# A change to a kernel

A Trainium2 kernel in raw Bass. Each change is traced through the code before it is run; then its result is given, and at the end why.

## The inputs

From the reference program:

~~~python
kernel_name = 'mk_cond_resid_d2_seqx_r2_80887e'
_drawn_inputs = setup_inputs
def setup_inputs(seed: int=0):
    np.random.seed(seed)
    _w = jnp.asarray
    def _rec_inputs():
        import jax
        import jax.numpy as jnp
        _rk = jax.random.key(seed)
        x = 0.5 + 0.2887 * jax.random.normal(jax.random.fold_in(_rk, 1), (2, 2048, 512), jnp.float32)
        _lenS = 2048 - jax.random.randint(jax.random.fold_in(_rk, 7), (2,), 0, max(1, 2048 // 4) + 1, jnp.int32)
        _lenS2 = 2048 - jax.random.randint(jax.random.fold_in(_rk, 8), (2,), 0, max(1, 2048 // 4) + 1, jnp.int32)
        condB_zX = jax.random.uniform(jax.random.fold_in(_rk, 11), (2,), jnp.float32, 0.0, 0.983423)
        condB_zY = jax.random.uniform(jax.random.fold_in(_rk, 12), (2,), jnp.float32, 0.0, 0.979075)
        condB_zR = jax.random.uniform(jax.random.fold_in(_rk, 13), (2,), jnp.float32, 0.0, 0.9968)
        itok_B_0_2 = jax.random.randint(jax.random.fold_in(_rk, 14), (2,), 0, 3, jnp.int32)
        return (x, condB_zX, condB_zY, condB_zR, itok_B_0_2)
    x, condB_zX, condB_zY, condB_zR, itok_B_0_2 = _rec_inputs()
    def _L0_cond_setup():
        import jax, jax.numpy as jnp
        import numpy as np
        key = jax.random.key(seed)
        k1, k2, k3, k4 = jax.random.split(key, 4)
        B, H, W = (64, 512, 512)
        return {'y': jax.random.uniform(k1, (B, H, W), dtype=jnp.float32), 'zX': jax.random.uniform(k2, (B, 1), dtype=jnp.float32), 'zY': jax.random.uniform(k3, (B, 1), dtype=jnp.float32), 'zR': jax.random.uniform(k4, (B, 1), dtype=jnp.float32), 'dx': 1, 'dy': 1}
    _L0_cond_all = _L0_cond_setup()
    _L0_cond_in = {k: v for k, v in _L0_cond_all.items() if k in ()}
    del _L0_cond_all
    def _L1_cond_setup():
        import jax, jax.numpy as jnp
        import numpy as np
        NEG_INF = -1e+30
        key = jax.random.key(seed)
        k1, k2, k3, k4, k5 = jax.random.split(key, 5)
        B, S, D, A = (16, 512, 512, 128)
        hidden = jax.random.normal(k1, (B, S, D), dtype=jnp.float32)
        W1 = jax.random.normal(k2, (D, A), dtype=jnp.float32) / np.sqrt(D)
        b1 = jax.random.normal(k3, (A,), dtype=jnp.float32) * 0.01
        v = jax.random.normal(k4, (A,), dtype=jnp.float32) / np.sqrt(A)
        prompt_type_ids = jax.random.randint(k5, (B,), 0, 3, dtype=jnp.int32)
        return {'hidden': hidden, 'W1': W1, 'b1': b1, 'v': v, 'prompt_type_ids': prompt_type_ids}
    _L1_cond_all = _L1_cond_setup()
    _L1_cond_in = {k: v for k, v in _L1_cond_all.items() if k in ('W1', 'b1', 'v')}
    del _L1_cond_all
    return {'x': x, 'condB_zX': condB_zX, 'condB_zY': condB_zY, 'condB_zR': condB_zR, 'itok_B_0_2': itok_B_0_2, 'L1_cond_W1': _L1_cond_in['W1'], 'L1_cond_b1': _L1_cond_in['b1'], 'L1_cond_v': _L1_cond_in['v']}
def setup_inputs(seed=0):
    import zlib
    import numpy as np
    out = dict(_drawn_inputs(seed))
    spreads = {}
    factors = {}
    for name, (base, spread) in spreads.items():
        noise = np.random.default_rng([zlib.crc32(name.encode()), seed]).standard_normal(out[name].shape)
        drawn = base * np.exp(spread * noise) if base else spread * noise
        out[name] = jnp.asarray(drawn.astype(out[name].dtype))
    for name, factor in factors.items():
        out[name] = (out[name] * factor).astype(out[name].dtype)
    return out
~~~

## The kernel

This version passes the check below. Parts that the changes do not touch are left out, as marked.

~~~python
from contextlib import ExitStack
import concourse.bass as bass
from concourse import mybir
NB = 2
S = 2048
D = 512
A = 128
P = 128
DC = D // P
R = P - 2
KG = 8
GB = 4
FULL = 2 * KG
REST = S - FULL * R
HALF = P // 2
PAIRS = NB * KG + 1
LAST = NB * FULL
TILES = LAST + 1
BIG = 1.0e30
V_MAX = 20.0
CLAMP = 80.0
XS = 4
OS = 7
WARM = 17
ORDER = (0, 2, 1, 3)
def build(nc, x, zX, zY, zR, itok, W1, b1, v, out):
    f32, i32 = mybir.dt.float32, mybir.dt.int32
    ALU, ACT = mybir.AluOpType, mybir.ActivationFunctionType
    ctx = ExitStack()
    with ctx:
        def sb(name, shape, dt=f32):
            return ctx.enter_context(nc.sbuf_tensor(name, shape, dt))
        def pb(name, shape):
            return ctx.enter_context(nc.psum_tensor(name, shape, f32))
        def sem(name):
            return ctx.enter_context(nc.semaphore(name))
        X1 = sb("X1", [P, TILES, D])
# ... lines 38 to 41 left out
        x1T = sb("x1T", [P, 2, DC, GB * P])
        outs = sb("outs", [P, OS, D])
        hT = sb("hT", [A, GB * P])
        M4 = sb("M4", [P, 2, GB, P])
        ident = sb("ident", [P, P])
        offd = sb("offd", [P, P])
        tri = sb("tri", [P, 3, P])
        maskT = sb("maskT", [P, 2, P])
        triC = sb("triC", [P, 2, P])
        onesC = sb("onesC", [P, 3, P])
        scl = sb("scl", [P, 2])
        bia = sb("bia", [P, 2])
        W1s = sb("W1s", [P, DC, A])
        b1s = sb("b1s", [A, 1])
        vs = sb("vs", [A, 1])
        vabs = sb("vabs", [A, 1])
# ... lines 58 to 60 left out
        one = sb("one", [P, 1])
        spare = sb("spare", [P, 1])
        cnti = sb("cnti", [P, FULL + 2], i32)
        cnt = sb("cnt", [P, FULL + 2])
        e = sb("e", [P, TILES])
        cs = sb("cs", [P, NB, FULL + 1])
        lc = sb("lc", [P, TILES])
        fac = sb("fac", [P, TILES])
# ... lines 69 to 75 left out
        fast = sb("fast", [P, NB])
# ... lines 77 to 79 left out
        XT = xs[:, :, :, :].rearrange("p a b d -> p (a b d)")
# ... lines 81 to 91 left out
        xps = pb("xps", [P, 2, D])
        tps = [pb(f"tps{k}", [P, D]) for k in range(2)]
        U = [pb(f"U{k}", [P, D]) for k in range(2)]
        hps = pb("hps", [P, D])
        sps = pb("sps", [P, D])
        LC = 64
# ... lines 98 to 103 left out
        s_msk = sem("s_msk")
# ... lines 105 to 107 left out
        s_v1 = sem("s_v1")
        s_bia = sem("s_bia")
# ... lines 110 to 114 left out
        s_ev = sem("s_ev")
        s_x1 = sem("s_x1")
        s_T = sem("s_T")
        s_xT = sem("s_xT")
        s_h = sem("s_h")
        s_hT = sem("s_hT")
        s_s = sem("s_s")
        s_e = sem("s_e")
        s_M = sem("s_M")
        s_cs = sem("s_cs")
        s_L = sem("s_L")
        s_lc = sem("s_lc")
        s_f = sem("s_f")
        s_c = sem("s_c")
        s_U = sem("s_U")
        s_o = sem("s_o")
# ... lines 131 to 142 left out
        def group(k):
            return (LAST,) if k == KG else tuple(range(GB * k, GB * k + GB))
        def in_order(j):
            return LAST if j == LAST else GB * (j // GB) + ORDER[j % GB]
        def place(i):
            k, b = divmod(i, GB)
            return b // 2, R * (2 * k + b % 2)
# ... lines 150 to 160 left out
        def _(sp):
            def load(p):
                to = xin[:, p % XS, :, :]
                if p >= XS:
                    sp.wait_ge(s_sq, p - XS + 1)
                    sp.wait_ge(s_xs, p - XS + 1)
                    sp.wait_ge(s_A, p - XS + 1)
                if p == PAIRS - 1:
                    for n in range(NB):
                        at = HALF * n
                        sp.dma_start(to[at:at + REST + 1, 0, :], x[n, S - REST - 1:S, :]).then_inc(s_x[p % XS][0], 16)
                        sp.dma_start(to[at + REST + 1:at + REST + 2, 0, :], x[n, S - 2:S - 1, :]).then_inc(s_x[p % XS][0], 16)
                    return
                for h, i in enumerate(tiles_of(p)):
                    n, r = place(i)
                    if r == 0:
                        sp.dma_start(to[2:P, h, :], x[n, 1:P - 1, :]).then_inc(s_x[p % XS][h], 16)
                        sp.dma_start(to[0:1, h, :], x[n, 1:2, :]).then_inc(s_x[p % XS][h], 16)
                        sp.dma_start(to[1:2, h, :], x[n, 0:1, :]).then_inc(s_x[p % XS][h], 16)
                    else:
                        sp.dma_start(to[:, h, :], x[n, r - 1:r - 1 + P, :]).then_inc(s_x[p % XS][h], 16)
            def store(j):
                i = in_order(j)
                src = outs[:, j % OS, :]
                sp.wait_ge(s_o, j + 1)
                if i == LAST:
                    for n in range(NB):
                        at = HALF * n + 1
                        sp.dma_start(out[n, S - REST:S, :], src[at:at + REST, :]).then_inc(s_store[j % OS], 16)
                else:
                    n, r = place(i)
                    sp.dma_start(out[n, r:r + R, :], src[1:R + 1, :]).then_inc(s_store[j % OS], 16)
            for p in range(XS):
                load(p)
            for k in range(KG + 1):
                for p in (2 * k + XS, 2 * k + XS + 1):
                    if p < PAIRS:
                        load(p)
                if k >= 1:
                    for m in range(GB):
                        store(GB * (k - 1) + m)
# ... lines 202 to 207 left out
        def _(act):
# ... lines 209 to 234 left out
            def keep_x1T(i):
                k = i // GB
                b = i - GB * k
                act.wait_ge(s_T, i + 1)
                if k >= 2:
                    act.wait_ge(s_h, k - 1)
                nc.scalar.activation(x1T[:, k % 2, :, b * P:(b + 1) * P],
                                     tps[i % 2][:, :].rearrange("p (c t) -> p c t", c=DC), ACT.Copy).then_inc(s_xT, 1)
            def tanh(k):
                w = P * len(group(k))
                act.wait_ge(s_h, k + 1)
                if k >= 1:
                    act.wait_ge(s_s, k)
                if k == 0:
                    act.wait_ge(s_w, 48)
                nc.scalar.activation(hT[:, 0:w], hps[:, 0:w], ACT.Tanh, bias=b1s[:, 0:1]).then_inc(s_hT, 1)
            def exp(k):
                i, w = GB * k, len(group(k))
                q = 1 if k == KG else 0
                act.wait_ge(s_s, k + 1)
                if k == 0:
                    act.wait_ge(s_bia, 2)
                nc.scalar.activation(e[:, i:i + w], sps[:, i:i + w], ACT.Exp,
                                     bias=bia[:, q:q + 1], scale=scl[:, q:q + 1]).then_inc(s_e, 1)
            def pair(p):
                if p < PAIRS:
                    x_scaled(p)
                    x_squared(p)
            pair(0)
            pair(1)
            pair(2)
            for k in range(KG + 1):
                for i in group(k):
                    keep_x1T(i)
                pair(2 * k + 3)
                tanh(k)
                pair(2 * k + 4)
                exp(k)
            act.wait_ge(s_fast, 1)
# ... lines 274 to 295 left out
        def _(pool):
            seq = [0]
            def link(ins):
                seq[0] += 1
                ins.then_inc(s_pool, 1)
                pool.wait_ge(s_pool, seq[0])
            def left_right(p):
                w = len(tiles_of(p))
                src, to = xs[:, p % 2, 0:w, :], lr[:, p % 3, 0:w, :]
                pool.wait_ge(s_xs, p + 1)
                if p >= 3:
                    pool.wait_ge(s_x1, p - 2)
                pool.tensor_tensor(to[:, :, 0:D:D - 1], src[:, :, 1:D - 1:D - 3], src[:, :, 1:D - 1:D - 3], ALU.add)
                pool.tensor_tensor(to[:, :, 1:D - 1], src[:, :, 0:D - 2], src[:, :, 2:D], ALU.add).then_inc(s_lr, 1)
            def add_lr(p):
                w = len(tiles_of(p))
                to = X1[:, 2 * p:2 * p + w, :]
                pool.wait_ge(s_ev, p + 1)
                pool.wait_ge(s_lr, p + 1)
                pool.tensor_tensor(to, to, lr[:, p % 3, 0:w, :], ALU.add).then_inc(s_x1, 1)
# ... lines 316 to 320 left out
            for side in (1, -1):
                link(pool.affine_select(out=offd[:, :], in_=offd[:, :], compare_op=ALU.not_equal, fill=1.0, base=side,
                                        pattern=[[-1, P]], channel_multiplier=1))
            pool.nop().then_inc(s_con, 1)
            def masks():
                link(pool.memset(scl[:, 0:1], 1.0))
                link(pool.affine_select(out=scl[:, 0:1], in_=scl[:, 0:1], compare_op=ALU.is_ge, fill=0.0, base=R,
                                        pattern=[[0, 1]], channel_multiplier=-1))
                link(pool.memset(scl[0:1, 0:1], 0.0))
                link(pool.memset(scl[:, 1:2], 0.0))
                for n in range(NB):
                    link(pool.memset(scl[HALF * n:HALF * n + REST, 1:2], 1.0))
                    link(pool.memset(scl[HALF * n:HALF * n + 1, 1:2], 0.0))
                    link(pool.memset(scl[HALF * n + REST:HALF * n + REST + 1, 1:2], 1.0))
                link(pool.memset(maskT[:, :, :], 1.0))
                link(pool.affine_select(out=maskT[:, 0, :], in_=maskT[:, 0, :], compare_op=ALU.is_ge, fill=0.0, base=0,
                                        pattern=[[1, P]], channel_multiplier=-1))
                link(pool.tensor_copy(maskT[:, 1, :], maskT[:, 0, :]))
                link(pool.memset(maskT[0:HALF, 1, HALF:P], 0.0))
                link(pool.tensor_copy(triC[:, :, :], maskT[:, :, :]))
                link(pool.memset(triC[0:1, :, 1:P], 0.0))
                link(pool.memset(triC[HALF:HALF + 1, 1, HALF + 1:P], 0.0))
                link(pool.tensor_copy(maskT[:, 0, 0:1], scl[:, 0:1]))
                link(pool.memset(onesC[:, :, :], 0.0))
                for q, (a, b) in enumerate(((1, P), (1, HALF), (HALF + 1, P))):
                    link(pool.tensor_copy(onesC[:, q, a:b], scl[:, 0:1].to_broadcast([P, b - a])))
                link(pool.iota(cnti[:, 0:FULL], pattern=[[R, FULL]], base=0, channel_multiplier=1))
                link(pool.iota(cnti[:, FULL:FULL + 2], pattern=[[-HALF, 2]], base=FULL * R, channel_multiplier=1))
                link(pool.tensor_copy(cnt[:, :], cnti[:, :]))
                link(pool.tensor_copy(cnt[HALF:P, FULL:FULL + 1], cnt[HALF:P, FULL + 1:FULL + 2]))
                link(pool.memset(cnt[0:1, :], 1.0))
                link(pool.memset(cs[:, :, 0:1], 0.0))
                pool.nop().then_inc(s_msk, 1)
# ... lines 354 to 356 left out
            left_right(2)
            masks()
            add_lr(1)
            for k in range(KG):
                if 2 * k + 3 < PAIRS:
                    left_right(2 * k + 3)
                add_lr(2 * k + 2)
                if 2 * k + 4 < PAIRS:
                    left_right(2 * k + 4)
                if 2 * k + 3 < PAIRS:
                    add_lr(2 * k + 3)
        @block.vector
        def _(dve):
            vec = nc.vector
            def chain(s):
                seq = [0]
                def link(ins):
                    seq[0] += 1
                    ins.then_inc(s, 1)
                    dve.wait_ge(s, seq[0])
                return link
            link = chain(s_dve)
            glink = [chain(s) for s in s_dg]
            def constants():
                dve.wait_ge(s_small, 48)
                for n in range(NB):
                    half = slice(HALF * n, HALF * (n + 1))
                    link(vec.tensor_copy(z[half, :, 2:3], z[half, :, n:n + 1]))
                link(vec.tensor_tensor(cdia[:, :], z[:, 0, :], z[:, 1, :], ALU.add))
                link(vec.scalar_tensor_tensor(out=cdia[:, :], in0=cdia[:, :], scalar=-2.0, in1=z[:, 2, :], op0=ALU.mult, op1=ALU.add))
                link(vec.tensor_scalar(cdia[:, :], cdia[:, :], 1.0, None, ALU.add))
                link(vec.tensor_scalar(nzR[:, :], z[:, 2, :], -1.0, None, ALU.mult))
                dve.wait_ge(s_con, 1)
            def tridiagonal(n):
                link(vec.tensor_scalar(tri[:, n, :], ident[:, :], cdia[:, n:n + 1], None, ALU.mult))
                vec.scalar_tensor_tensor(out=tri[:, n, :], in0=offd[:, :], scalar=z[:, 1, n:n + 1], in1=tri[:, n, :],
                                         op0=ALU.mult, op1=ALU.add).then_inc(s_tri, 1)
            def evict(p):
                w, n = len(tiles_of(p)), kind(p)
                dve.wait_ge(s_A, p + 1)
                dve.wait_ge(s_sq, p + 1)
                vec.scalar_tensor_tensor(out=X1[:, 2 * p:2 * p + w, :], in0=sq[:, p % 3, 0:w, :], scalar=nzR[:, n:n + 1],
                                         in1=xps[:, 0:w, :], op0=ALU.mult, op1=ALU.add).then_inc(s_ev, 1)
# ... lines 400 to 402 left out
            def biases():
                dve.wait_ge(s_v1, 1)
                dve.wait_ge(s_msk, 1)
                for q in range(2):
                    vec.tensor_scalar(bia[:, q:q + 1], scl[:, q:q + 1], sps[:, 511:512], -1.0, ALU.mult, ALU.mult).then_inc(s_bia, 1)
            def flags():
                dve.wait_ge(s_ti, 16)
                link(vec.tensor_copy(tf[:, :], ti[:, :]))
                link(vec.tensor_scalar(t[:, 0, :], tf[:, :], 0.0, None, ALU.is_equal))
                link(vec.tensor_scalar(t[:, 1, :], tf[:, :], 1.0, None, ALU.is_equal))
                link(vec.tensor_tensor(t[:, 2, :], t[:, 0, :], t[:, 1, :], ALU.add))
                link(vec.tensor_scalar(t[:, 2, :], t[:, 2, :], -1.0, 1.0, ALU.mult, ALU.add))
                for k, flag in enumerate((1, 0, 2)):
                    link(vec.tensor_scalar(allow[:, k, :], t[:, flag, :], -1.0, 1.0, ALU.mult, ALU.add))
                link(vec.tensor_scalar(pen[:, :, :], allow[:, :, :], BIG, -BIG, ALU.mult, ALU.add))
                link(vec.tensor_tensor(cslope[:, :], t[:, 0, :], t[:, 1, :], ALU.subtract))
                link(vec.tensor_scalar(cbase[:, :], t[:, 1, :], float(S + 1), None, ALU.mult))
                link(vec.scalar_tensor_tensor(out=cbase[:, :], in0=t[:, 2, :], scalar=float(S - 1), in1=cbase[:, :],
                                              op0=ALU.mult, op1=ALU.add))
                link(vec.tensor_scalar(fast[:, :], t[:, 0, :], 0.0, None, ALU.mult))
                link(vec.tensor_scalar(fast[:, :], fast[:, :], sps[:, 511:512], V_MAX, ALU.add, ALU.is_le))
                link(vec.tensor_tensor(fast[:, :], fast[:, :], t[:, 0, :], ALU.mult))
                vec.tensor_copy(fasti[:, :], fast[:, :]).then_inc(s_fast, 1)
            def first_carries():
                for n in range(NB):
                    i = 2 * n
                    dve.wait_ge(s_T, i + 1)
                    vec.memset(X1[0:1, i, :], 0.0).then_inc(s_c, 1)
            def carry(j):
                i = in_order(j)
                n, r = place(i)
                at, to = 0, i + 1 if i % 2 == 0 else i + GB - 1
                if r == R * (FULL - 1):
                    at, to = HALF * n, LAST
                dve.wait_ge(s_T, to + 1)
                dve.wait_ge(s_o, j + 1)
                vec.tensor_copy(X1[at:at + 1, to, :], outs[0:1, j % OS, :]).then_inc(s_c, 1)
            def weights(k):
                i, w = GB * k, len(group(k))
                dve.wait_ge(s_e, k + 1)
                if k >= 2:
                    dve.wait_ge(s_U, GB * (k - 1))
                if k == 0:
                    dve.wait_ge(s_msk, 1)
                mask = maskT[:, 1 if k == KG else 0, :].rearrange("p (o j) -> p o j", o=1).to_broadcast([P, w, P])
                each = e[:, i:i + w].rearrange("p (b o) -> p b o", o=1).to_broadcast([P, w, P])
                vec.tensor_tensor(M4[:, k % 2, 0:w, :], mask, each, ALU.mult).then_inc(s_M, 1)
                if k < KG:
                    for n in range(NB):
                        if k >= 1:
                            dve.wait_ge(s_cs, 2 * k)
                        vec.tensor_tensor_scan(cs[:, n, 2 * k + 1:2 * k + 3], one[:, 0:1].to_broadcast([P, 2]),
                                               e[:, i + 2 * n:i + 2 * n + 2], cs[:, n, 2 * k:2 * k + 1],
                                               ALU.mult, ALU.add).then_inc(s_cs, 1)
            def factors(k):
                i, w = GB * k, len(group(k))
                dve.wait_ge(s_L, k + 1)
                if k == KG:
                    vec.tensor_tensor(lc[:, i:i + 1], sps[:, LC + i:LC + i + 1], cnt[:, FULL:FULL + 1], ALU.mult).then_inc(s_lc, 1)
                else:
                    count = cnt[:, 2 * k:2 * k + 2].rearrange("p (o h) -> p o h", o=1).to_broadcast([P, NB, 2])
                    vec.tensor_tensor(lc[:, i:i + w].rearrange("p (n h) -> p n h", n=NB),
                                      sps[:, LC + i:LC + i + w].rearrange("p (n h) -> p n h", n=NB), count, ALU.mult).then_inc(s_lc, 1)
                dve.wait_ge(s_lc, k + 1)
                vec.reciprocal(fac[:, i:i + w], lc[:, i:i + w]).then_inc(s_f, 1)
            def output(j):
                i = in_order(j)
                dve.wait_ge(s_U, j + 1)
                dve.wait_ge(s_f, j // GB + 1)
                if j >= OS:
                    dve.wait_ge(s_store[j % OS], 16 * (j // OS))
                vec.scalar_tensor_tensor(out=outs[:, j % OS, :], in0=U[j % 2][:, :], scalar=fac[:, i:i + 1], in1=X1[:, i, :],
                                         op0=ALU.mult, op1=ALU.add).then_inc(s_o, 1)
                if j < LAST:
                    carry(j)
# ... lines 478 to 481 left out
            tridiagonal(2)
# ... lines 483 to 485 left out
            for k in range(KG + 1):
                j = GB * (k - 1)
                if 2 * k + 2 < PAIRS:
                    evict(2 * k + 2)
                if k == 0:
                    flags()
                    first_carries()
                else:
                    output(j)
                    output(j + 1)
                if 2 * k + 3 < PAIRS:
                    evict(2 * k + 3)
                weights(k)
                if k >= 1:
                    output(j + 2)
                    output(j + 3)
                factors(k)
            output(LAST)
# ... lines 504 to 608 left out
        def _(pe):
            mm = nc.tensor.matmul
            def stencil(p):
                n = kind(p)
                if p >= 1:
                    pe.wait_ge(s_ev, p)
                pe.wait_ge(s_tri, n + 1)
                for h, i in enumerate(tiles_of(p)):
                    x_there(pe, p, h)
                    last = mm(xps[:, h, :], tri[:, n, :], xin[:, p % XS, h, :], start=True, stop=True)
                last.then_inc(s_A, 1)
            def turn(i):
                pe.wait_ge(s_x1, i // 2 + 1)
                if i >= 2:
                    pe.wait_ge(s_xT, i - 1)
                for c in range(DC):
                    last = nc.tensor.transpose(tps[i % 2][:, c * P:(c + 1) * P], X1[:, i, c * P:(c + 1) * P], ident[:, :])
                last.then_inc(s_T, 1)
            def w1_product(k):
                w = P * len(group(k))
                pe.wait_ge(s_xT, group(k)[-1] + 1)
                if k >= 1:
                    pe.wait_ge(s_hT, k)
                else:
                    pe.wait_ge(s_w, 48)
                for c in range(DC):
                    last = mm(hps[:, 0:w], W1s[:, c, :], x1T[:, k % 2, c, 0:w], start=(c == 0), stop=(c == DC - 1))
                last.then_inc(s_h, 1)
            def scores(k):
                pe.wait_ge(s_hT, k + 1)
                if k >= 1:
                    pe.wait_ge(s_f, k)
                else:
                    pe.wait_ge(s_bia, 2)
                    pe.wait_ge(s_fast, 1)
                for b, i in enumerate(group(k)):
                    last = mm(sps[:, i:i + 1], hT[:, b * P:(b + 1) * P], vs[:, 0:1], start=True, stop=True)
                last.then_inc(s_s, 1)
            def lengths(k):
                i, w = GB * k, len(group(k))
                to = sps[:, LC + i:LC + i + w]
                pe.wait_ge(s_e, k + 1)
                pe.wait_ge(s_msk, 1)
                if k == KG:
                    pe.wait_ge(s_cs, 2 * KG)
                    mm(to, triC[:, 1, :], e[:, i:i + 1], start=True, stop=False)
                    mm(to, onesC[:, 1, :], cs[:, 0, FULL:FULL + 1], start=False, stop=False)
                    mm(to, onesC[:, 2, :], cs[:, 1, FULL:FULL + 1], start=False, stop=True).then_inc(s_L, 1)
                else:
                    pe.wait_ge(s_cs, 2 * (k + 1))
                    mm(to, triC[:, 0, :], e[:, i:i + w], start=True, stop=False)
                    mm(to, onesC[:, 0, :], cs[:, :, 2 * k:2 * k + 2], start=False, stop=True).then_inc(s_L, 1)
            def pooled(j):
                i, k = in_order(j), j // GB
                pe.wait_ge(s_M, k + 1)
                pe.wait_ge(s_c, j + 2 if j == LAST else j + 1)
                if j >= 2:
                    pe.wait_ge(s_o, j - 1)
                mm(U[j % 2][:, :], M4[:, k % 2, i - GB * k, :], X1[:, i, :], start=True, stop=True).then_inc(s_U, 1)
            pe.wait_ge(s_con, 1)
            for _ in range(WARM):
                mm(hps[:, 0:P], ident[:, :], ident[:, :], start=True, stop=True)
            stencil(0)
            stencil(1)
            pe.wait_ge(s_vabs, 1)
            pe.wait_ge(s_one, 1)
            mm(sps[:, 511:512], one[:, 0:1].to_broadcast([A, P]), vabs[:, :], start=True, stop=True).then_inc(s_v1, 1)
            for k in range(KG + 1):
                j = GB * (k - 1)
                tiles = group(k)
                for i in tiles[0:2]:
                    turn(i)
                if 2 * k + 2 < PAIRS:
                    stencil(2 * k + 2)
                for i in tiles[2:]:
                    turn(i)
# ... lines 685 to 687 left out
                w1_product(k)
                if 2 * k + 3 < PAIRS:
                    stencil(2 * k + 3)
                scores(k)
                if k >= 1:
# ... lines 693 to 695 left out
            pooled(LAST)
_INS = ["x", "condB_zX", "condB_zY", "condB_zR", "itok_B_0_2", "L1_cond_W1", "L1_cond_b1", "L1_cond_v"]
def kernel(**inputs):
# ... lines 699 to 703 left out
    for name in _INS:
        a = np.ascontiguousarray(inputs[name])
        arrays[f"in_{name}"] = a
        args.append(nc.dram_tensor(f"in_{name}", a.shape, mybir.dt.from_np(a.dtype), kind="ExternalInput").ap())
    out = nc.dram_tensor("out", (NB, S, D), mybir.dt.float32, kind="ExternalOutput").ap()
# ... lines 709 to 712 left out
~~~

## The check

Each version is built for the chip and then run in the instruction-level simulator with its race detector on. The run must end, and the outputs must be finite and agree with the reference within bounds. A version can fail by a data race, a semaphore race, a deadlock, NaN or inf, wrong values, a read of memory that it has not written, or a refusal by the build. The simulator fills memory that was never written with NaN and refuses most reads of bytes that still belong to an earlier tile.

## Change 1, to the kernel above

~~~diff
--- before.py
+++ after.py
@@ -20,9 +20,10 @@
 V_MAX = 20.0
 CLAMP = 80.0
 XS = 4
-OS = 7
+OS = 6
 WARM = 17
 ORDER = (0, 2, 1, 3)
+FILL = 8
 def build(nc, x, zX, zY, zR, itok, W1, b1, v, out):
     f32, i32 = mybir.dt.float32, mybir.dt.int32
     ALU, ACT = mybir.AluOpType, mybir.ActivationFunctionType
@@ -42,7 +43,9 @@
         x1T = sb("x1T", [P, 2, DC, GB * P])
         outs = sb("outs", [P, OS, D])
         hT = sb("hT", [A, GB * P])
+        hTz = sb("hTz", [A, P])
         M4 = sb("M4", [P, 2, GB, P])
+        Mz = sb("Mz", [P, P])
         ident = sb("ident", [P, P])
         offd = sb("offd", [P, P])
         tri = sb("tri", [P, 3, P])
@@ -64,7 +67,6 @@
         cnt = sb("cnt", [P, FULL + 2])
         e = sb("e", [P, TILES])
         cs = sb("cs", [P, NB, FULL + 1])
-        lc = sb("lc", [P, TILES])
         fac = sb("fac", [P, TILES])
         ti = sb("ti", [P, NB], i32)
         tf = sb("tf", [P, NB])
@@ -94,13 +96,14 @@
         U = [pb(f"U{k}", [P, D]) for k in range(2)]
         hps = pb("hps", [P, D])
         sps = pb("sps", [P, D])
-        LC = 64
+        LC, LN = 64, 128
         s_x = [[sem(f"s_x_slot{k}_{h}") for h in range(2)] for k in range(XS)]
         s_small = sem("s_small")
         s_ti = sem("s_ti")
         s_w = sem("s_w")
         s_one = sem("s_one")
         s_con = sem("s_con")
+        s_pat = sem("s_pat")
         s_msk = sem("s_msk")
         s_pool = sem("s_pool")
         s_tri = sem("s_tri")
@@ -118,12 +121,15 @@
         s_xT = sem("s_xT")
         s_h = sem("s_h")
         s_hT = sem("s_hT")
+        s_hz = sem("s_hz")
+        s_hzT = sem("s_hzT")
         s_s = sem("s_s")
         s_e = sem("s_e")
         s_M = sem("s_M")
         s_cs = sem("s_cs")
         s_L = sem("s_L")
         s_lc = sem("s_lc")
+        s_Lz = sem("s_Lz")
         s_f = sem("s_f")
         s_c = sem("s_c")
         s_U = sem("s_U")
@@ -141,7 +147,7 @@
         def kind(p):
             return 2 if p == PAIRS - 1 else p % 2
         def group(k):
-            return (LAST,) if k == KG else tuple(range(GB * k, GB * k + GB))
+            return tuple(range(GB * k, GB * k + GB))
         def in_order(j):
             return LAST if j == LAST else GB * (j // GB) + ORDER[j % GB]
         def place(i):
@@ -190,15 +196,16 @@
                 else:
                     n, r = place(i)
                     sp.dma_start(out[n, r:r + R, :], src[1:R + 1, :]).then_inc(s_store[j % OS], 16)
-            for p in range(XS):
+            for p in range(2 * XS):
                 load(p)
             for k in range(KG + 1):
-                for p in (2 * k + XS, 2 * k + XS + 1):
-                    if p < PAIRS:
-                        load(p)
-                if k >= 1:
-                    for m in range(GB):
-                        store(GB * (k - 1) + m)
+                j = GB * (k - 1)
+                for h in range(2):
+                    if 2 * k + 2 * XS + h < PAIRS:
+                        load(2 * k + 2 * XS + h)
+                    if k >= 1:
+                        store(j + 2 * h)
+                        store(j + 2 * h + 1)
             store(LAST)
             for q in range(OS):
                 sp.wait_ge(s_store[q], stored(q))
@@ -241,35 +248,68 @@
                 nc.scalar.activation(x1T[:, k % 2, :, b * P:(b + 1) * P],
                                      tps[i % 2][:, :].rearrange("p (c t) -> p c t", c=DC), ACT.Copy).then_inc(s_xT, 1)
             def tanh(k):
-                w = P * len(group(k))
                 act.wait_ge(s_h, k + 1)
                 if k >= 1:
                     act.wait_ge(s_s, k)
                 if k == 0:
                     act.wait_ge(s_w, 48)
-                nc.scalar.activation(hT[:, 0:w], hps[:, 0:w], ACT.Tanh, bias=b1s[:, 0:1]).then_inc(s_hT, 1)
+                nc.scalar.activation(hT[:, :], hps[:, :], ACT.Tanh, bias=b1s[:, 0:1]).then_inc(s_hT, 1)
+            def tanh_last():
+                act.wait_ge(s_hz, 1)
+                nc.scalar.activation(hTz[:, :], xps[:, 0, 0:P], ACT.Tanh, bias=b1s[:, 0:1]).then_inc(s_hzT, 1)
             def exp(k):
-                i, w = GB * k, len(group(k))
-                q = 1 if k == KG else 0
+                i = GB * k
                 act.wait_ge(s_s, k + 1)
                 if k == 0:
                     act.wait_ge(s_bia, 2)
-                nc.scalar.activation(e[:, i:i + w], sps[:, i:i + w], ACT.Exp,
-                                     bias=bia[:, q:q + 1], scale=scl[:, q:q + 1]).then_inc(s_e, 1)
+                nc.scalar.activation(e[:, i:i + GB], sps[:, i:i + GB], ACT.Exp,
+                                     bias=bia[:, 0:1], scale=scl[:, 0:1]).then_inc(s_e, 1)
+            def exp_last():
+                act.wait_ge(s_s, KG)
+                nc.scalar.activation(e[:, LAST:TILES], sps[:, LAST:TILES], ACT.Exp,
+                                     bias=bia[:, 1:2], scale=scl[:, 1:2]).then_inc(s_e, 1)
+            def weights(k):
+                act.wait_ge(s_e, k + 1)
+                if k >= 2:
+                    act.wait_ge(s_U, GB * (k - 1))
+                if k == 0:
+                    act.wait_ge(s_msk, 1)
+                for m in range(GB):
+                    i = in_order(GB * k + m)
+                    nc.scalar.activation(M4[:, k % 2, i - GB * k, :], maskT[:, 0, :], ACT.Copy, scale=e[:, i:i + 1]).then_inc(s_M, 1)
+            def weights_last():
+                act.wait_ge(s_e, KG + 1)
+                nc.scalar.activation(Mz[:, :], maskT[:, 1, :], ACT.Copy, scale=e[:, LAST:TILES]).then_inc(s_M, 1)
             def pair(p):
                 if p < PAIRS:
                     x_scaled(p)
                     x_squared(p)
-            pair(0)
-            pair(1)
-            pair(2)
-            for k in range(KG + 1):
-                for i in group(k):
-                    keep_x1T(i)
-                pair(2 * k + 3)
+            for p in range(3):
+                pair(p)
+            for i in (0, 1):
+                keep_x1T(i)
+            pair(3)
+            for i in (2, 3):
+                keep_x1T(i)
+            pair(4)
+            for k in range(KG):
+                pair(2 * k + 5)
                 tanh(k)
-                pair(2 * k + 4)
+                if k + 1 < KG:
+                    for i in group(k + 1)[0:2]:
+                        keep_x1T(i)
                 exp(k)
+                if k + 1 < KG:
+                    for i in group(k + 1)[2:4]:
+                        keep_x1T(i)
+                else:
+                    exp_last()
+                weights(k)
+                if k + 2 == KG:
+                    keep_x1T(LAST)
+                    tanh_last()
+                pair(2 * k + 6)
+            weights_last()
             act.wait_ge(s_fast, 1)
             short = [act.value_load(fasti[0:1, n:n + 1]) for n in range(NB)]
             for n in range(NB):
@@ -322,49 +362,42 @@
                 link(pool.affine_select(out=offd[:, :], in_=offd[:, :], compare_op=ALU.not_equal, fill=1.0, base=side,
                                         pattern=[[-1, P]], channel_multiplier=1))
             pool.nop().then_inc(s_con, 1)
-            def masks():
-                link(pool.memset(scl[:, 0:1], 1.0))
-                link(pool.affine_select(out=scl[:, 0:1], in_=scl[:, 0:1], compare_op=ALU.is_ge, fill=0.0, base=R,
-                                        pattern=[[0, 1]], channel_multiplier=-1))
-                link(pool.memset(scl[0:1, 0:1], 0.0))
-                link(pool.memset(scl[:, 1:2], 0.0))
-                for n in range(NB):
-                    link(pool.memset(scl[HALF * n:HALF * n + REST, 1:2], 1.0))
-                    link(pool.memset(scl[HALF * n:HALF * n + 1, 1:2], 0.0))
-                    link(pool.memset(scl[HALF * n + REST:HALF * n + REST + 1, 1:2], 1.0))
-                link(pool.memset(maskT[:, :, :], 1.0))
-                link(pool.affine_select(out=maskT[:, 0, :], in_=maskT[:, 0, :], compare_op=ALU.is_ge, fill=0.0, base=0,
+            link(pool.memset(scl[:, 0:1], 1.0))
+            link(pool.affine_select(out=scl[:, 0:1], in_=scl[:, 0:1], compare_op=ALU.is_ge, fill=0.0, base=R,
+                                    pattern=[[0, 1]], channel_multiplier=-1))
+            link(pool.memset(scl[0:1, 0:1], 0.0))
+            link(pool.memset(maskT[:, :, :], 1.0))
+            for q in range(2):
+                link(pool.affine_select(out=maskT[:, q, :], in_=maskT[:, q, :], compare_op=ALU.is_ge, fill=0.0, base=0,
                                         pattern=[[1, P]], channel_multiplier=-1))
-                link(pool.tensor_copy(maskT[:, 1, :], maskT[:, 0, :]))
-                link(pool.memset(maskT[0:HALF, 1, HALF:P], 0.0))
-                link(pool.tensor_copy(triC[:, :, :], maskT[:, :, :]))
-                link(pool.memset(triC[0:1, :, 1:P], 0.0))
-                link(pool.memset(triC[HALF:HALF + 1, 1, HALF + 1:P], 0.0))
-                link(pool.tensor_copy(maskT[:, 0, 0:1], scl[:, 0:1]))
-                link(pool.memset(onesC[:, :, :], 0.0))
-                for q, (a, b) in enumerate(((1, P), (1, HALF), (HALF + 1, P))):
-                    link(pool.tensor_copy(onesC[:, q, a:b], scl[:, 0:1].to_broadcast([P, b - a])))
-                link(pool.iota(cnti[:, 0:FULL], pattern=[[R, FULL]], base=0, channel_multiplier=1))
-                link(pool.iota(cnti[:, FULL:FULL + 2], pattern=[[-HALF, 2]], base=FULL * R, channel_multiplier=1))
-                link(pool.tensor_copy(cnt[:, :], cnti[:, :]))
-                link(pool.tensor_copy(cnt[HALF:P, FULL:FULL + 1], cnt[HALF:P, FULL + 1:FULL + 2]))
-                link(pool.memset(cnt[0:1, :], 1.0))
-                link(pool.memset(cs[:, :, 0:1], 0.0))
-                pool.nop().then_inc(s_msk, 1)
+            link(pool.iota(cnti[:, 0:FULL], pattern=[[R, FULL]], base=0, channel_multiplier=1))
+            link(pool.iota(cnti[:, FULL:FULL + 2], pattern=[[-HALF, 2]], base=FULL * R, channel_multiplier=1))
+            pool.nop().then_inc(s_pat, 1)
+            def sums(k):
+                for h in range(2):
+                    pool.wait_ge(s_e, k + 1)
+                    pool.wait_ge(s_cs, 2 * k + h + 1)
+                    q = 2 * k + h
+                    pool.tensor_tensor(cs[:, :, q + 1], cs[:, :, q], e[:, GB * k + h:GB * k + h + 3:2], ALU.add).then_inc(s_cs, 1)
             left_right(0)
             left_right(1)
             add_lr(0)
+            add_lr(1)
             left_right(2)
-            masks()
-            add_lr(1)
+            add_lr(2)
+            left_right(3)
+            left_right(4)
+            add_lr(3)
             for k in range(KG):
-                if 2 * k + 3 < PAIRS:
-                    left_right(2 * k + 3)
-                add_lr(2 * k + 2)
+                if 2 * k + 5 < PAIRS:
+                    left_right(2 * k + 5)
                 if 2 * k + 4 < PAIRS:
-                    left_right(2 * k + 4)
-                if 2 * k + 3 < PAIRS:
-                    add_lr(2 * k + 3)
+                    add_lr(2 * k + 4)
+                sums(k)
+                if 2 * k + 6 < PAIRS:
+                    left_right(2 * k + 6)
+                if 2 * k + 5 < PAIRS:
+                    add_lr(2 * k + 5)
         @block.vector
         def _(dve):
             vec = nc.vector
@@ -377,6 +410,26 @@
                 return link
             link = chain(s_dve)
             glink = [chain(s) for s in s_dg]
+            def masks():
+                dve.wait_ge(s_pat, 1)
+                link(vec.memset(scl[:, 1:2], 0.0))
+                for n in range(NB):
+                    link(vec.memset(scl[HALF * n:HALF * n + REST, 1:2], 1.0))
+                    link(vec.memset(scl[HALF * n:HALF * n + 1, 1:2], 0.0))
+                    link(vec.memset(scl[HALF * n + REST:HALF * n + REST + 1, 1:2], 1.0))
+                link(vec.memset(maskT[0:HALF, 1, HALF:P], 0.0))
+                link(vec.tensor_copy(triC[:, :, :], maskT[:, :, :]))
+                link(vec.memset(triC[0:1, :, 1:P], 0.0))
+                link(vec.memset(triC[HALF:HALF + 1, 1, HALF + 1:P], 0.0))
+                link(vec.tensor_copy(maskT[:, 0, 0:1], scl[:, 0:1]))
+                link(vec.memset(onesC[:, :, :], 0.0))
+                for q, (a, b) in enumerate(((1, P), (1, HALF), (HALF + 1, P))):
+                    link(vec.tensor_copy(onesC[:, q, a:b], scl[:, 0:1].to_broadcast([P, b - a])))
+                link(vec.tensor_copy(cnt[:, :], cnti[:, :]))
+                link(vec.tensor_copy(cnt[HALF:P, FULL:FULL + 1], cnt[HALF:P, FULL + 1:FULL + 2]))
+                link(vec.memset(cnt[0:1, :], 1.0))
+                vec.memset(cs[:, :, 0:1], 0.0).then_inc(s_cs, 1)
+                vec.nop().then_inc(s_msk, 1)
             def constants():
                 dve.wait_ge(s_small, 48)
                 for n in range(NB):
@@ -404,7 +457,7 @@
                 dve.wait_ge(s_v1, 1)
                 dve.wait_ge(s_msk, 1)
                 for q in range(2):
-                    vec.tensor_scalar(bia[:, q:q + 1], scl[:, q:q + 1], sps[:, 511:512], -1.0, ALU.mult, ALU.mult).then_inc(s_bia, 1)
+                    vec.tensor_scalar(bia[:, q:q + 1], scl[:, q:q + 1], U[0][:, 0:1], -1.0, ALU.mult, ALU.mult).then_inc(s_bia, 1)
             def flags():
                 dve.wait_ge(s_ti, 16)
                 link(vec.tensor_copy(tf[:, :], ti[:, :]))
@@ -420,7 +473,7 @@
                 link(vec.scalar_tensor_tensor(out=cbase[:, :], in0=t[:, 2, :], scalar=float(S - 1), in1=cbase[:, :],
                                               op0=ALU.mult, op1=ALU.add))
                 link(vec.tensor_scalar(fast[:, :], t[:, 0, :], 0.0, None, ALU.mult))
-                link(vec.tensor_scalar(fast[:, :], fast[:, :], sps[:, 511:512], V_MAX, ALU.add, ALU.is_le))
+                link(vec.tensor_scalar(fast[:, :], fast[:, :], U[0][:, 0:1], V_MAX, ALU.add, ALU.is_le))
                 link(vec.tensor_tensor(fast[:, :], fast[:, :], t[:, 0, :], ALU.mult))
                 vec.tensor_copy(fasti[:, :], fast[:, :]).then_inc(s_fast, 1)
             def first_carries():
@@ -434,37 +487,22 @@
                 at, to = 0, i + 1 if i % 2 == 0 else i + GB - 1
                 if r == R * (FULL - 1):
                     at, to = HALF * n, LAST
+                dve.wait_ge(s_U, j + 1)
                 dve.wait_ge(s_T, to + 1)
-                dve.wait_ge(s_o, j + 1)
-                vec.tensor_copy(X1[at:at + 1, to, :], outs[0:1, j % OS, :]).then_inc(s_c, 1)
-            def weights(k):
-                i, w = GB * k, len(group(k))
-                dve.wait_ge(s_e, k + 1)
-                if k >= 2:
-                    dve.wait_ge(s_U, GB * (k - 1))
-                if k == 0:
-                    dve.wait_ge(s_msk, 1)
-                mask = maskT[:, 1 if k == KG else 0, :].rearrange("p (o j) -> p o j", o=1).to_broadcast([P, w, P])
-                each = e[:, i:i + w].rearrange("p (b o) -> p b o", o=1).to_broadcast([P, w, P])
-                vec.tensor_tensor(M4[:, k % 2, 0:w, :], mask, each, ALU.mult).then_inc(s_M, 1)
-                if k < KG:
-                    for n in range(NB):
-                        if k >= 1:
-                            dve.wait_ge(s_cs, 2 * k)
-                        vec.tensor_tensor_scan(cs[:, n, 2 * k + 1:2 * k + 3], one[:, 0:1].to_broadcast([P, 2]),
-                                               e[:, i + 2 * n:i + 2 * n + 2], cs[:, n, 2 * k:2 * k + 1],
-                                               ALU.mult, ALU.add).then_inc(s_cs, 1)
+                vec.tensor_copy(X1[at:at + 1, to, :], U[j % 2][0:1, :]).then_inc(s_c, 1)
             def factors(k):
-                i, w = GB * k, len(group(k))
+                i = GB * k
                 dve.wait_ge(s_L, k + 1)
-                if k == KG:
-                    vec.tensor_tensor(lc[:, i:i + 1], sps[:, LC + i:LC + i + 1], cnt[:, FULL:FULL + 1], ALU.mult).then_inc(s_lc, 1)
-                else:
-                    count = cnt[:, 2 * k:2 * k + 2].rearrange("p (o h) -> p o h", o=1).to_broadcast([P, NB, 2])
-                    vec.tensor_tensor(lc[:, i:i + w].rearrange("p (n h) -> p n h", n=NB),
-                                      sps[:, LC + i:LC + i + w].rearrange("p (n h) -> p n h", n=NB), count, ALU.mult).then_inc(s_lc, 1)
+                count = cnt[:, 2 * k:2 * k + 2].rearrange("p (o h) -> p o h", o=1).to_broadcast([P, NB, 2])
+                vec.tensor_tensor(sps[:, LN + i:LN + i + GB].rearrange("p (n h) -> p n h", n=NB),
+                                  sps[:, LC + i:LC + i + GB].rearrange("p (n h) -> p n h", n=NB), count, ALU.mult).then_inc(s_lc, 1)
                 dve.wait_ge(s_lc, k + 1)
-                vec.reciprocal(fac[:, i:i + w], lc[:, i:i + w]).then_inc(s_f, 1)
+                vec.reciprocal(fac[:, i:i + GB], sps[:, LN + i:LN + i + GB]).then_inc(s_f, 1)
+            def factors_last():
+                dve.wait_ge(s_Lz, 1)
+                vec.tensor_tensor(sps[:, LN + LAST:LN + TILES], sps[:, LC + LAST:LC + TILES], cnt[:, FULL:FULL + 1], ALU.mult).then_inc(s_lc, 1)
+                dve.wait_ge(s_lc, KG + 1)
+                vec.reciprocal(fac[:, LAST:TILES], sps[:, LN + LAST:LN + TILES]).then_inc(s_f, 1)
             def output(j):
                 i = in_order(j)
                 dve.wait_ge(s_U, j + 1)
@@ -473,33 +511,38 @@
                     dve.wait_ge(s_store[j % OS], 16 * (j // OS))
                 vec.scalar_tensor_tensor(out=outs[:, j % OS, :], in0=U[j % 2][:, :], scalar=fac[:, i:i + 1], in1=X1[:, i, :],
                                          op0=ALU.mult, op1=ALU.add).then_inc(s_o, 1)
-                if j < LAST:
-                    carry(j)
+            masks()
             constants()
             tridiagonal(0)
             tridiagonal(1)
             evict(0)
-            tridiagonal(2)
             absolute()
             evict(1)
             biases()
-            for k in range(KG + 1):
+            evict(2)
+            flags()
+            evict(3)
+            first_carries()
+            tridiagonal(2)
+            for k in range(KG):
                 j = GB * (k - 1)
-                if 2 * k + 2 < PAIRS:
-                    evict(2 * k + 2)
-                if k == 0:
-                    flags()
-                    first_carries()
-                else:
-                    output(j)
-                    output(j + 1)
-                if 2 * k + 3 < PAIRS:
-                    evict(2 * k + 3)
-                weights(k)
+                if 2 * k + 4 < PAIRS:
+                    evict(2 * k + 4)
                 if k >= 1:
-                    output(j + 2)
-                    output(j + 3)
+                    for m in (0, 1):
+                        carry(j + m)
+                        output(j + m)
+                if 2 * k + 5 < PAIRS:
+                    evict(2 * k + 5)
+                if k >= 1:
+                    for m in (2, 3):
+                        carry(j + m)
+                        output(j + m)
                 factors(k)
+            factors_last()
+            for j in range(GB * (KG - 1), LAST):
+                carry(j)
+                output(j)
             output(LAST)
             def general(n):
                 lk = glink[n]
@@ -625,75 +668,101 @@
                     last = nc.tensor.transpose(tps[i % 2][:, c * P:(c + 1) * P], X1[:, i, c * P:(c + 1) * P], ident[:, :])
                 last.then_inc(s_T, 1)
             def w1_product(k):
-                w = P * len(group(k))
-                pe.wait_ge(s_xT, group(k)[-1] + 1)
+                pe.wait_ge(s_xT, GB * k + GB)
                 if k >= 1:
                     pe.wait_ge(s_hT, k)
                 else:
                     pe.wait_ge(s_w, 48)
                 for c in range(DC):
-                    last = mm(hps[:, 0:w], W1s[:, c, :], x1T[:, k % 2, c, 0:w], start=(c == 0), stop=(c == DC - 1))
+                    last = mm(hps[:, :], W1s[:, c, :], x1T[:, k % 2, c, :], start=(c == 0), stop=(c == DC - 1))
                 last.then_inc(s_h, 1)
+            def w1_last():
+                pe.wait_ge(s_xT, TILES)
+                pe.wait_ge(s_ev, PAIRS)
+                for c in range(DC):
+                    last = mm(xps[:, 0, 0:P], W1s[:, c, :], x1T[:, KG % 2, c, 0:P], start=(c == 0), stop=(c == DC - 1))
+                last.then_inc(s_hz, 1)
             def scores(k):
                 pe.wait_ge(s_hT, k + 1)
                 if k >= 1:
                     pe.wait_ge(s_f, k)
+                for b, i in enumerate(group(k)):
+                    last = mm(sps[:, i:i + 1], hT[:, b * P:(b + 1) * P], vs[:, 0:1], start=True, stop=True)
+                if k == KG - 1:
+                    pe.wait_ge(s_hzT, 1)
+                    last = mm(sps[:, LAST:TILES], hTz[:, :], vs[:, 0:1], start=True, stop=True)
+                last.then_inc(s_s, 1)
+            def lengths(k):
+                i = GB * k
+                to = sps[:, LC + i:LC + i + GB]
+                pe.wait_ge(s_e, KG + 1 if k == KG - 1 else k + 1)
+                pe.wait_ge(s_msk, 1)
+                pe.wait_ge(s_cs, 2 * k + 2)
+                mm(to, triC[:, 0, :], e[:, i:i + GB], start=True, stop=False)
+                mm(to, onesC[:, 0, :], cs[:, :, 2 * k:2 * k + 2], start=False, stop=True).then_inc(s_L, 1)
+            def lengths_last():
+                to = sps[:, LC + LAST:LC + TILES]
+                pe.wait_ge(s_cs, 2 * KG + 1)
+                mm(to, triC[:, 1, :], e[:, LAST:TILES], start=True, stop=False)
+                mm(to, onesC[:, 1, :], cs[:, 0, FULL:FULL + 1], start=False, stop=False)
+                mm(to, onesC[:, 2, :], cs[:, 1, FULL:FULL + 1], start=False, stop=True).then_inc(s_Lz, 1)
+            def pooled(j):
+                i, k = in_order(j), j // GB
+                pe.wait_ge(s_M, j + 1)
+                pe.wait_ge(s_c, j + 2 if j == LAST else j + 1)
+                if j >= 2:
+                    pe.wait_ge(s_o, j - 1)
                 else:
                     pe.wait_ge(s_bia, 2)
                     pe.wait_ge(s_fast, 1)
-                for b, i in enumerate(group(k)):
-                    last = mm(sps[:, i:i + 1], hT[:, b * P:(b + 1) * P], vs[:, 0:1], start=True, stop=True)
-                last.then_inc(s_s, 1)
-            def lengths(k):
-                i, w = GB * k, len(group(k))
-                to = sps[:, LC + i:LC + i + w]
-                pe.wait_ge(s_e, k + 1)
-                pe.wait_ge(s_msk, 1)
-                if k == KG:
-                    pe.wait_ge(s_cs, 2 * KG)
-                    mm(to, triC[:, 1, :], e[:, i:i + 1], start=True, stop=False)
-                    mm(to, onesC[:, 1, :], cs[:, 0, FULL:FULL + 1], start=False, stop=False)
-                    mm(to, onesC[:, 2, :], cs[:, 1, FULL:FULL + 1], start=False, stop=True).then_inc(s_L, 1)
-                else:
-                    pe.wait_ge(s_cs, 2 * (k + 1))
-                    mm(to, triC[:, 0, :], e[:, i:i + w], start=True, stop=False)
-                    mm(to, onesC[:, 0, :], cs[:, :, 2 * k:2 * k + 2], start=False, stop=True).then_inc(s_L, 1)
-            def pooled(j):
-                i, k = in_order(j), j // GB
-                pe.wait_ge(s_M, k + 1)
-                pe.wait_ge(s_c, j + 2 if j == LAST else j + 1)
-                if j >= 2:
-                    pe.wait_ge(s_o, j - 1)
-                mm(U[j % 2][:, :], M4[:, k % 2, i - GB * k, :], X1[:, i, :], start=True, stop=True).then_inc(s_U, 1)
+                weights = Mz[:, :] if j == LAST else M4[:, k % 2, i - GB * k, :]
+                mm(U[j % 2][:, :], weights, X1[:, i, :], start=True, stop=True).then_inc(s_U, 1)
+            def warm(count):
+                for _ in range(count):
+                    mm(hps[:, 0:P], ident[:, :], ident[:, :], start=True, stop=True)
             pe.wait_ge(s_con, 1)
-            for _ in range(WARM):
-                mm(hps[:, 0:P], ident[:, :], ident[:, :], start=True, stop=True)
+            warm(WARM)
             stencil(0)
+            warm(FILL)
             stencil(1)
             pe.wait_ge(s_vabs, 1)
             pe.wait_ge(s_one, 1)
-            mm(sps[:, 511:512], one[:, 0:1].to_broadcast([A, P]), vabs[:, :], start=True, stop=True).then_inc(s_v1, 1)
-            for k in range(KG + 1):
+            mm(U[0][:, 0:1], one[:, 0:1].to_broadcast([A, P]), vabs[:, :], start=True, stop=True).then_inc(s_v1, 1)
+            stencil(2)
+            for i in (0, 1):
+                turn(i)
+            stencil(3)
+            warm(FILL)
+            for i in (2, 3):
+                turn(i)
+            for k in range(KG):
                 j = GB * (k - 1)
-                tiles = group(k)
-                for i in tiles[0:2]:
-                    turn(i)
-                if 2 * k + 2 < PAIRS:
-                    stencil(2 * k + 2)
-                for i in tiles[2:]:
-                    turn(i)
+                w1_product(k)
+                if 2 * k + 4 < PAIRS:
+                    stencil(2 * k + 4)
+                if k + 1 < KG:
+                    for i in group(k + 1)[0:2]:
+                        turn(i)
                 if k >= 1:
                     pooled(j)
                     pooled(j + 1)
-                w1_product(k)
-                if 2 * k + 3 < PAIRS:
-                    stencil(2 * k + 3)
                 scores(k)
+                if k + 1 < KG:
+                    for i in group(k + 1)[2:4]:
+                        turn(i)
+                if 2 * k + 5 < PAIRS:
+                    stencil(2 * k + 5)
+                if k + 2 == KG:
+                    turn(LAST)
                 if k >= 1:
                     pooled(j + 2)
                     pooled(j + 3)
                 lengths(k)
-            pooled(LAST)
+                if k + 2 == KG:
+                    w1_last()
+            lengths_last()
+            for j in range(GB * (KG - 1), TILES):
+                pooled(j)
 _INS = ["x", "condB_zX", "condB_zY", "condB_zR", "itok_B_0_2", "L1_cond_W1", "L1_cond_b1", "L1_cond_v"]
 def kernel(**inputs):
     import numpy as np
~~~

### Trace

**1. The hunks, in order.**
- `OS` 7→6, new `FILL`. New `hTz`, `Mz`; `lc` is dropped.
- `LN = 128` names product columns in the `sps` bank. New semaphores: `s_pat`, `s_hz`, `s_hzT`, `s_Lz`.
- `group(KG)` is no longer special.
- SP: eight loads come first, then loads and stores interleave.
- ACT: `tanh_last`, `exp_last`, `weights` and `weights_last` write hTz, e, M4 and Mz.
- Pool: masks are partly moved out, and `sums` writes cs.
- DVE: `masks`; biases and flags read `U[0][:, 0:1]`; `carry` reads U; `factors` writes sps columns LN.
- PE: `w1_last` goes to xps, `lengths_last` to sps; `pooled` picks Mz for the last tile; the order is new.

**2. Space.** `outs` loses 2048 bytes per partition and `lc` 132, while `hTz` and `Mz` add 512 each. SBUF use falls.

**3. Can SP block?** `load(7)` waits `s_A >= 4`, which is stencil(3), before any store is needed. At k=0 it loads 8 and 9, waiting for stencils 4 and 5. At k=1, load(10) needs stencil(6), then store(0) and store(1), then load(11) needs stencil(7), which PE reaches after pooled(0) and pooled(1). output(6) waits `s_store[0] >= 16`, and store(0) was issued at k=1. At k=4, load(16) waits `s_A >= 13`; stencil(12) is PE's second item at k=4. output(32) waits slot 2 for 80, supplied by stores 2, 8, 14, 20 and 26. No cycle here.

**4. Masks across engines.** Pool links each of its mask instructions before `s_pat`, and DVE waits for it. Every DVE mask write up to `cnt[0:1]` is linked before `vec.nop().then_inc(s_msk, 1)`. Only the cs memset is unlinked, but it raises `s_cs` to 1 itself, and `sums(0)` waits for 1. The nop's early increment therefore exposes nothing.

**5. Running sums.** For q = 2k+h, `sums` waits for q+1, reads cs column q plus e columns 4k+h and 4k+h+2 (one per batch), and lifts `s_cs` to q+2. lengths(0) needs columns 0 and 1 and waits for 2. lengths(7) waits for 16. lengths_last reads column 16 and waits for 17. The values and counts agree.

**6. U bank.** v_abs is now written to U[0]. pooled(0) and pooled(1) wait `s_bia` 2 and `s_fast` 1, so both DVE readers are done. pooled(j) waits `s_o >= j - 1` and `s_c >= j + 1`. The latter means carry(j-2), because first_carries supplies 2 and carry(j) brings the count to j+3. Both U readers are covered.

**7. xps reuse.** w1_last waits `s_ev >= PAIRS` = 17, so evict(16) has read xps. PE issues stencil(16) at k=6, before it. keep_x1T(32) waits `s_h >= 7` for slot 0, and scores(7) waits `s_hzT` 1. turn(32) needs `s_x1` 17, which Pool gives at k=6. This closes with no cycle.

**8. M4.** ACT raises `s_M` once per tile, and pooled(j) waits j+1. weights(2) waits `s_U >= 4`, and pooled(3) is issued at PE k=1. The last tile gets increment 33, on Mz.

**9. Does the new carry hold the same number?** Formerly it copied row 0 of `outs`, which is `U[0]*fac + X1[0, i]`. `maskT[:, 0, 0:1]` is a copy of `scl[:, 0:1]`, and `memset(scl[0:1, 0:1], 0.0)` remains. So M4[0, 0] = 0·e, and U row 0 sums rows 1 to 126 only. fac row 0 is 1: e row 0 is exp(0), triC[0,0] = 1, onesC column 0 is 0 and cnt row 0 is 1. The old carry was therefore the chunk sum plus the previous carry; the new `vec.tensor_copy(X1[at:at + 1, to, :], U[j % 2][0:1, :])` loses the previous carry. The second chunk is right, since the first carry is zero; from the third chunk the prefix is short. These values are finite but wrong wherever the fast path's result is kept. Whether general overwrites a batch is decided in lines left out.

**10. sps bank, first and middle trips.** The Trainium skill's PSUM page says that two different engines among TensorE, ScalarE and VectorE touching one bank and quadrant together collide, even at disjoint columns. sps is one bank, shared by scores (columns 0–32), lengths (64–96) and products (128–160). scores(k) waits `s_f >= k`, so factors(k-1) has left the bank. exp(k) follows `s_s`, and lengths(k) waits for `s_e`. factors(k) follows `s_L`, and PE's next sps write is scores(k+1), which waits `s_f >= k+1`. For k=0 and k=4 the bank passes from engine to engine in order.

**11. sps bank, last trip.** lengths(7) waits `s_e >= 9`, so exp(7) and exp_last are finished. Its last matmul raises `s_L` to 8. DVE in factors(7) then reads sps columns 92–95, writes 156–159 and reads those for the reciprocal, which gives `s_f` 8. PE's next instructions are lengths_last, whose only wait is `pe.wait_ge(s_cs, 2 * KG + 1)`. Could 17 imply factors(7)? It comes from Pool's sums(7), which waits `s_e >= 8` and s_cs only. Pool never waits on s_f or s_lc. No scores(8) remains to carry the former `s_f` wait.
The matmuls into column 96, across all 128 partitions, are thus unordered with three DVE accesses to the same bank. Column ranges are disjoint, but the bank and quadrants are shared. DVE is freed by lengths(7) exactly when PE moves on, so overlap is likely in time as well.

**12. Remaining tail.** factors_last waits `s_Lz` 1, and the last pooled(28) to pooled(32) write U, not sps. DVE runs factors(7), factors_last and then carry(28), which PE supplies after lengths_last; no cycle.

**13. Weighing.** Two faults stand. The short carry appears only when outputs are compared, and only for a batch on the fast path. The unordered sps accesses, PE lengths_last against DVE factors(7), exist on every schedule and are met during the run. The run is expected to stop on that PSUM bank conflict, with wrong values as the second possibility.

Verdict before the run: it fails with a data race (chance of passing: 4 in 100).

### Result

The version failed with a data race.

~~~text
PsumBankConflict: PSUM bank conflict (core 0): DVE READ(sps) and the earlier PE WRITE(sps) both use PSUM bank 7, partitions 0-31, and nothing orders them: the earlier instruction is PE instruction #315 and engine DVE is only synchronized with PE instructions through #312.
Prior Instruction I-3773 :  PE Matmult out=[dt.float32@sps_set+96:[[512, 128], [1, 1]]] in=[dt.float32@cs_set+33:[[34, 128], [1, 1]], dt.float32@onesC_set+256:[[384, 128], [1, 128]]] start_tensor_calc=False stop_tensor_calc=True tile_size=(128, 128) tile_position=(0, 0)  update:S[s_Lz]++1
Current Instruction I-1169 : DVE TensorTensor wait:S[s_L]>=8 out=[dt.float32@sps_set+156:[[512, 128], [1, 4]]] in=[dt.float32@sps_set+92:[[512, 128], [1, 4]], dt.float32@cnt_set+14:[[18, 128], [0, 2], [1, 2]]] op=AluOpType.mult  update:S[s_lc]++1
~~~

## Trying a fix

Step 11 found it: PE #315 is `lengths_last` writing column 96, I-1169 the `factors(7)` product; DVE knows PE only through #312. `lengths_last` must wait for `s_f` 8. Step 9's short carry is mended too, by adding `X1[0:1, i, :]` back.

~~~diff
--- before.py
+++ after.py
@@ -490,5 +490,5 @@
                 dve.wait_ge(s_U, j + 1)
                 dve.wait_ge(s_T, to + 1)
-                vec.tensor_copy(X1[at:at + 1, to, :], U[j % 2][0:1, :]).then_inc(s_c, 1)
+                vec.tensor_tensor(X1[at:at + 1, to, :], U[j % 2][0:1, :], X1[0:1, i, :], ALU.add).then_inc(s_c, 1)
             def factors(k):
                 i = GB * k
@@ -704,4 +704,5 @@
                 to = sps[:, LC + LAST:LC + TILES]
                 pe.wait_ge(s_cs, 2 * KG + 1)
+                pe.wait_ge(s_f, KG)
                 mm(to, triC[:, 1, :], e[:, LAST:TILES], start=True, stop=False)
                 mm(to, onesC[:, 1, :], cs[:, 0, FULL:FULL + 1], start=False, stop=False)
~~~

The reciprocal of `factors(7)` raises `s_f` to 8 and needs only `s_L` 8, so the new wait ends the overlap without a cycle. The carry's added read of `X1` is ordered: `s_U` at j+1 follows `pooled(j)`, which waited for `s_c` at j+1. Remaining risks are the sum's output starting at partition 64 for the second batch, and a fault in the last trip that the stop hid. Passing is likely. Chance of passing: 86 in 100.

The patched version passed the check.

The passing run confirms that the ordered tail ends and gives right values in the simulator; the patched version was not run on a chip. The patch cures the bank fault. The words "needs only `s_L` 8" above leave something out: the reciprocal also waits for `s_lc` 8, and on DVE it stands behind `carry` and `output` of 26 and 27. None of these waits for `lengths_last` or a later PE instruction, so there is still no cycle. It gives up the overlap of the `lengths_last` matmuls with `factors(7)`. Moving the last tile's sum and product to `hps`, which the printed lines leave idle after `tanh(7)`, could keep it; that was not run, and the left-out lines may use `hps`. The carry hunk was not tested alone, so its need is not proven by a run.

## Why change 1 failed

The rule, from the message and the Trainium skill's PSUM page: two different engines must not access one bank and quadrant together, even at disjoint columns. Before the change, PE passed `scores(8)` with `pe.wait_ge(s_f, k)` before the last lengths. That call was removed and its wait went with it. The page measures `PSUM_COLLISION` with wrong reads or dropped writes, so on a chip the accesses can raise that error and spoil data when they overlap.

The trace in hindsight. The verdict was right, and step 11 decided it: `s_cs` 17 lets PE go on without `s_f`. Its remark on timing does not follow: `factors(7)` also stands behind `carry(27)` and `output(27)` on DVE, so `lengths(7)` alone does not free it. The report needs only that nothing orders the two accesses.

Step 9's second fault follows from the printed lines, but the failing run stopped before any comparison, so its wrong values were not seen. The patched version adds the previous carry back in `carry`. Whether `general` would have hidden the short prefix rests on left-out lines, as step 9 says.

The patched version's run supports the no-deadlock findings of steps 3, 7 and 12.

To carry over. When a last, special iteration is split off or its matmuls are moved next to the previous one, list the waits that went with the removed call. Check for each PSUM bank and 32-partition quadrant that different engines using it, even at disjoint columns, are still ordered.
